# Attention plus top-2 MoE kernel: tile tags used by the rarely taken overflow-block body of the expert phase

A Trainium2 kernel in Tile, reviewed for correctness before it was run.

## The reference

~~~python
import numpy as np
import jax
import jax.numpy as jnp
def _softmax(x, axis=-1):
    return jax.nn.softmax(x, axis=axis)
def _gelu(x):
    return jax.nn.gelu(x, approximate=True)
def _silu(x):
    return jax.nn.silu(x)
def _sigmoid(x):
    return jax.nn.sigmoid(x)
def _layernorm(x, axis=-1, eps=1e-05):
    m = jnp.mean(x, axis=axis, keepdims=True)
    v = jnp.var(x, axis=axis, keepdims=True)
    return (x - m) / jnp.sqrt(v + eps)
def _scatter_add(tgt, idx, src, axis=0):
    return tgt.at[idx].add(src)
def _segment_sum(src, seg, n):
    return jax.ops.segment_sum(src, seg, n)
kernel_name = 'mk_prb_d1_jaxref_r8_73d949'
def setup_inputs(seed: int=0):
    np.random.seed(seed)
    _w = jnp.asarray
    def _L0_attn_setup():
        import jax, jax.numpy as jnp
        import numpy as np
        from math import sqrt
        ROPE_BASE = 6000.0
        def _rope_tables(seq_len, rope_dim, dtype):
            inv_freq = 1.0 / ROPE_BASE ** (jnp.arange(0, rope_dim, 2, dtype=jnp.float32) / rope_dim)
            t = jnp.arange(seq_len, dtype=jnp.float32)
            freqs = jnp.outer(t, inv_freq)
            emb = jnp.concatenate([freqs, freqs], axis=-1)
            return (jnp.cos(emb).astype(dtype), jnp.sin(emb).astype(dtype))
        def _rotate_half(x):
            x1, x2 = jnp.split(x, 2, axis=-1)
            return jnp.concatenate([-x2, x1], axis=-1)
        key = jax.random.key(seed)
        k1, k2, k3 = jax.random.split(key, 3)
        B, S, D = (2, 256, 128)
        H, DK = (16, 64)
        x = jax.random.normal(k1, (B, S, D), dtype=jnp.float32)
        W_qkv = jax.random.normal(k2, (3, H, DK, D), dtype=jnp.float32) * 0.02
        W_o = jax.random.normal(k3, (D, H * DK), dtype=jnp.float32) * 0.02
        return {'x': x, 'W_qkv': W_qkv, 'W_o': W_o}
    _L0_attn_in = _L0_attn_setup()
    def _L0_ffn_setup():
        import jax, jax.numpy as jnp
        import numpy as np
        TOP_K = 2
        key = jax.random.key(seed)
        ks = jax.random.split(key, 5)
        B, T, D, F, E = (2, 256, 128, 512, 8)
        x = jax.random.normal(ks[0], (B, T, D), dtype=jnp.float32)
        router_w = jax.random.normal(ks[1], (D, E + 1), dtype=jnp.float32) * 0.02
        router_b = jax.random.normal(ks[2], (E + 1,), dtype=jnp.float32) * 0.02
        w1 = jax.random.normal(ks[3], (E, D, F), dtype=jnp.float32) * 0.02
        w2 = jax.random.normal(ks[4], (E, F, D), dtype=jnp.float32) * 0.02
        return {'x': x, 'router_w': router_w, 'router_b': router_b, 'w1': w1, 'w2': w2}
    _L0_ffn_in = _L0_ffn_setup()
    _d = {'L0_attn_x': _L0_attn_in['x'], 'L0_attn_W_qkv': _L0_attn_in['W_qkv'], 'L0_attn_W_o': _L0_attn_in['W_o'], 'L0_ffn_router_w': _L0_ffn_in['router_w'], 'L0_ffn_router_b': _L0_ffn_in['router_b'], 'L0_ffn_w1': _L0_ffn_in['w1'], 'L0_ffn_w2': _L0_ffn_in['w2']}
    _x0 = _d['L0_attn_x']
    _d['L0_attn_x'] = jax.random.normal(jax.random.fold_in(jax.random.key(seed), 1), (32, 256, 128), dtype=_x0.dtype)
    del _x0
    return _d
def reference(L0_attn_x, L0_attn_W_qkv, L0_attn_W_o, L0_ffn_router_w, L0_ffn_router_b, L0_ffn_w1, L0_ffn_w2):
    def _L0_attn_ref(x, W_qkv, W_o):
        import jax, jax.numpy as jnp
        import numpy as np
        from math import sqrt
        ROPE_BASE = 6000.0
        def _rope_tables(seq_len, rope_dim, dtype):
            inv_freq = 1.0 / ROPE_BASE ** (jnp.arange(0, rope_dim, 2, dtype=jnp.float32) / rope_dim)
            t = jnp.arange(seq_len, dtype=jnp.float32)
            freqs = jnp.outer(t, inv_freq)
            emb = jnp.concatenate([freqs, freqs], axis=-1)
            return (jnp.cos(emb).astype(dtype), jnp.sin(emb).astype(dtype))
        def _rotate_half(x):
            x1, x2 = jnp.split(x, 2, axis=-1)
            return jnp.concatenate([-x2, x1], axis=-1)
        B, S, D = x.shape
        _, H, DK, _ = W_qkv.shape
        rope_dim = DK // 2
        qkv = jnp.einsum('bsm,qhdm->bqhsd', x, W_qkv)
        cos, sin = _rope_tables(S, rope_dim, x.dtype)
        qk = qkv[:, :2, :, :, :rope_dim]
        qk_rot = qk * cos + _rotate_half(qk) * sin
        qkv = qkv.at[:, :2, :, :, :rope_dim].set(qk_rot)
        Q, K, V = (qkv[:, 0], qkv[:, 1], qkv[:, 2])
        scores = jnp.einsum('bhqd,bhkd->bhqk', Q, K)
        causal = jnp.triu(jnp.ones((S, S), dtype=bool), k=1)
        scores = jnp.where(causal, -jnp.inf, scores) / sqrt(DK)
        attn = jax.nn.softmax(scores, axis=-1)
        out = jnp.einsum('bhqk,bhkd->bhqd', attn, V)
        out = out.transpose(0, 2, 1, 3).reshape(B, S, H * DK)
        return jnp.einsum('bsh,dh->bsd', out, W_o)
    def _L0_ffn_ref(x, router_w, router_b, w1, w2):
        import jax, jax.numpy as jnp
        import numpy as np
        TOP_K = 2
        E = w1.shape[0]
        logits = x @ router_w + router_b
        probs = jax.nn.softmax(logits, axis=-1)
        top_v, top_i = jax.lax.top_k(probs, TOP_K)
        gates = jnp.sum(jax.nn.one_hot(top_i, E + 1, dtype=x.dtype) * top_v[..., None], axis=-2)
        h = jax.nn.gelu(jnp.einsum('btd,edf->ebtf', x, w1), approximate=False)
        y = jnp.einsum('ebtf,efd->ebtd', h, w2)
        out = jnp.einsum('bte,ebtd->btd', gates[..., :E], y) + gates[..., E:] * x
        return out
    x = L0_attn_x
    xn = _layernorm(x, axis=-1)
    x = x + _L0_attn_ref(xn, L0_attn_W_qkv, L0_attn_W_o) + _L0_ffn_ref(xn, L0_ffn_router_w, L0_ffn_router_b, L0_ffn_w1, L0_ffn_w2)
    return x
_drawn_inputs = setup_inputs
def setup_inputs(seed=0):
    import zlib
    import numpy as np
    out = dict(_drawn_inputs(seed))
    spreads = {}
    factors = {'L0_ffn_router_b': 4.64,
     'L0_ffn_w1': 5.693,
     'L0_ffn_w2': 5.602,
     'L0_attn_W_qkv': 2.808,
     'L0_attn_W_o': 2.831}
    for name, (base, spread) in spreads.items():
        noise = np.random.default_rng([zlib.crc32(name.encode()), seed]).standard_normal(out[name].shape)
        drawn = base * np.exp(spread * noise) if base else spread * noise
        out[name] = jnp.asarray(drawn.astype(out[name].dtype))
    for name, factor in factors.items():
        out[name] = (out[name] * factor).astype(out[name].dtype)
    return out
~~~

## The kernel before

This version deadlocked:

~~~text
DeadlockException: Deadlock detected!
Tile xhl2_15555 (needed by I-15556, InstDMACopy from kernel.py::208) is waiting for a slot of tag 'xhl2' (without tag= or offset=, a tile's tag is its name) of pool 'p2' (bufs=2); all of that tag's slots are held by xhl2_14573, xhl2_15044.
Tile xt_15456 (needed by I-15457, InstDMACopy from kernel.py::631) is waiting for a slot of tag 'xt' (without tag= or offset=, a tile's tag is its name) of pool 'p3' (bufs=3); all of that tag's slots are held by xt_14630, xt_14888, xt_15191.
Tile wt_14190 (needed by I-14189, BassTileConditionalBlock from kernel.py::805) is waiting for a slot of tag 'v' of pool 'p2' (bufs=2); only 1 of that tag's slots is held (by v_11096), but this control-flow block can't start until as many are free as its body uses.
If the tiles on a line above must be live at the same time, raise bufs= for their tag or give some of them another tag.
  line 904, in kernel: with tile.TileContext(nc) as tc:
~~~

~~~python
import math
from contextlib import ExitStack
import numpy as np
import concourse.bass as bass
import concourse.tile as tile
from concourse import mybir
from concourse.masks import make_identity
from concourse._compat import with_exitstack
F32 = mybir.dt.float32
F32R = mybir.dt.float32r
BF16 = mybir.dt.bfloat16
I32 = mybir.dt.int32
U32 = mybir.dt.uint32
AF = mybir.ActivationFunctionType
ALU = mybir.AluOpType
AX = mybir.AxisListType
PSUM = bass.MemoryType.PSUM
DRAM = bass.MemoryType.DRAM
P = 128
SEQ = 256
D = 128
H = 16
DK = 64
FF = 512
E = 8
E1 = 9
GT = 512
BLK = 512
BIG = 1.0e30
ROPE_BASE = 6000.0
def n_blocks(ntok):
    return 2 * ntok // BLK + E - 1
@with_exitstack
def tile_attention_moe(
    ctx: ExitStack,
    tc: tile.TileContext,
    x: bass.AP,
    wqk: bass.AP,
    wv: bass.AP,
    wo: bass.AP,
    rw: bass.AP,
    rb: bass.AP,
    w1: bass.AP,
    w2: bass.AP,
    rope: bass.AP,
    mask: bass.AP,
    tri: bass.AP,
    iota: bass.AP,
    out: bass.AP,
):
    nc = tc.nc
    NB_, S_, D_ = x.shape
    NTOK = NB_ * S_
    NT = NTOK // P
    NG = NTOK // GT
    NBLK = n_blocks(NTOK)
    NSLOT = NBLK * BLK
    NROW = NSLOT + NTOK
    NJ = NTOK // BLK
    xf = x.rearrange("b s d -> (b s) d")
    of = out.rearrange("b s d -> (b s) d")
    def grp(ap, g):
        return ap[g * GT : (g + 1) * GT, :].rearrange("(n p) d -> p n d", p=P)
    dram = ctx.enter_context(tc.tile_pool(name="dram", bufs=1, space=DRAM))
    dr3 = ctx.enter_context(tc.tile_pool(name="dr3", bufs=3, space=DRAM))
    cp = ctx.enter_context(tc.tile_pool(name="cp", bufs=1))
    p1 = ctx.enter_context(tc.tile_pool(name="p1", bufs=1))
    p2 = ctx.enter_context(tc.tile_pool(name="p2", bufs=2))
    p3 = ctx.enter_context(tc.tile_pool(name="p3", bufs=3))
    p4 = ctx.enter_context(tc.tile_pool(name="p4", bufs=4))
    p6 = ctx.enter_context(tc.tile_pool(name="p6", bufs=6))
    psA = ctx.enter_context(tc.tile_pool(name="psA", bufs=2, space=PSUM))
    psS = ctx.enter_context(tc.tile_pool(name="psS", bufs=2, space=PSUM))
    psT = ctx.enter_context(tc.tile_pool(name="psT", bufs=2, space=PSUM))
    psO = ctx.enter_context(tc.tile_pool(name="psO", bufs=1, space=PSUM))
    psY = ctx.enter_context(tc.tile_pool(name="psY", bufs=1, space=PSUM))
    xnd = dram.tile([NTOK, D], F32, name="xnd")
    xnt = dram.tile([NG, P, 2, GT], F32, name="xnt")
    accd = dram.tile([NTOK, D], F32, name="accd")
    xg = dram.tile([NROW, D], F32, name="xg")
    wsc = dram.tile([E * P, 4 * FF], F32, name="wsc")
    eps = cp.tile([P, 1], F32, name="eps")
    nc.vector.memset(eps, 1e-5)
    warm = cp.tile([P, 1], F32, name="warm")
    nc.scalar.activation(warm, eps, AF.Sqrt)
    ident = cp.tile([P, P], F32, name="ident")
    make_identity(nc, ident)
    rope_sb = cp.tile([P, 2, SEQ], F32, name="rope_sb")
    mask_sb = cp.tile([P, 384], F32, name="mask_sb")
    cosb = rope_sb[:, 0:1, :].to_broadcast([P, 2, SEQ])
    sinb = rope_sb[:, 1:2, :].to_broadcast([P, 2, SEQ])
    def split(hi, lo, src):
        nc.scalar.copy(hi, src)
        nc.vector.tensor_tensor(out=lo, in0=src, in1=hi.bitcast(F32), op=ALU.subtract)
    def mm3(ps, ah, al, bh, bl, first=True, last=True):
        nc.tensor.matmul(ps, ah, bh, start=first, stop=False)
        nc.tensor.matmul(ps, ah, bl, start=False, stop=False)
        nc.tensor.matmul(ps, al, bh, start=False, stop=last)
    NQK = 2 * 2 * 4 * P
    wqk_h = cp.tile([P, NQK], F32R, name="wqk_h")
    wqk_l = cp.tile([P, NQK], F32R, name="wqk_l")
    wv_h = cp.tile([P, H * DK], F32R, name="wv_h")
    wv_l = cp.tile([P, H * DK], F32R, name="wv_l")
    wo_h = cp.tile([P, 8, P], F32R, name="wo_h")
    wo_l = cp.tile([P, 8, P], F32R, name="wo_l")
    rw_hl = cp.tile([P, 2, 16], F32R, name="rw_hl")
    def load_split(hi, lo, src):
        n = src.shape[1]
        t = p2.tile([P, 1024], F32, tag="wt", name="wtmp")
        nc.sync.dma_start(t[:, :n], src)
        for c in range(0, n, 512):
            d = slice(c, min(n, c + 512))
            split(hi[:, d], lo[:, d], t[:, d])
    def wqk_half(hq):
        c = slice(hq * 1024, (hq + 1) * 1024)
        load_split(wqk_h[:, c], wqk_l[:, c], wqk[:, c])
    rwt = cp.tile([P, 16], F32, name="rwt")
    rbb = cp.tile([P, E1], F32, name="rbb")
    def weights_rest():
        nc.vector.memset(rwt, 0.0)
        nc.sync.dma_start(rwt[:, :E1], rw)
        split(rw_hl[:, 0], rw_hl[:, 1], rwt)
        nc.sync.dma_start(rbb, rb.partition_broadcast(P))
        load_split(wo_h.rearrange("p a b -> p (a b)"), wo_l.rearrange("p a b -> p (a b)"), wo)
    tri_sb = cp.tile([P, P], BF16, name="tri_sb")
    ones_sb = cp.tile([P, P], BF16, name="ones_sb")
    NIO = iota.shape[1]
    iota_sb = cp.tile([P, NIO], F32, name="iota_sb")
    def route_constants():
        trit = p2.tile([P, P], F32, tag="trit", name="trit", bufs=1)
        nc.sync.dma_start(trit, tri)
        nc.vector.tensor_copy(tri_sb, trit)
        nc.vector.memset(ones_sb, 1.0)
        nc.sync.dma_start(iota_sb, iota)
    io_e = iota_sb[:, 0:E1]
    io_blk = iota_sb[:, 16 : 16 + NBLK]
    io_thr = iota_sb[:, 16 + NBLK : 16 + NBLK + NJ]
    io_p = iota_sb[:, NIO - 1 : NIO]
    io_tri = iota_sb[:, NIO - 65 : NIO - 1]
    rstd = cp.tile([P, NT], F32, name="rstd")
    mv = cp.tile([P, NT, 2], F32, name="mv")
    def load_x(g):
        xt = p3.tile([P, 4, D], F32, tag="xt", name="xt")
        nc.sync.dma_start(xt, grp(xf, g))
        return xt
    def moments(g, xt, i0, i1):
        bs = [p4.tile([P, 6], F32, tag="bs", name="bs") for _ in range(i0, i1)]
        for i in range(i0, i1):
            nc.vector.bn_stats(out=bs[i - i0], in_=xt[:, i, :])
        for i in range(i0, i1):
            nc.vector.bn_aggr(out=mv[:, g * 4 + i, :], in_=bs[i - i0])
    def spread(g0, g1):
        sl = slice(g0 * 4, g1 * 4)
        nc.scalar.activation(rstd[:, sl], mv[:, sl, 1], AF.Sqrt, bias=eps)
        nc.vector.reciprocal(rstd[:, sl], rstd[:, sl])
    lg = cp.tile([P, NT, E1], F32, name="lg")
    FIRST, MIDDLE, TURN, LAST = range(4)
    later = {}
    now = [0]
    def after(n, point, f):
        later.setdefault((now[0] + n, point), []).append(f)
    def run(point):
        q = later.pop((now[0], point), [])
        if point == TURN and len(q) > 1:
            later.setdefault((now[0] + 1, point), [])[:0] = q[1:]
            q = q[:1]
        for f in q:
            f()
    def norm(g, xt, xn, i0, i1):
        for i in range(i0, i1):
            t = g * 4 + i
            nc.vector.tensor_scalar(
                out=xn[:, i, :], in0=xt[:, i, :], scalar1=mv[:, t, 0:1], scalar2=rstd[:, t : t + 1],
                op0=ALU.subtract, op1=ALU.mult,
            )
        if i1 == 4:
            nc.sync.dma_start(grp(xnd, g), xn)
    def new_xn():
        return p2.tile([P, 4, D], F32, tag="xn", name="xn")
    def turn_x(xn):
        ps = psA.tile([P, GT], F32, tag="psA", name="ps_xt")
        for i in range(4):
            nc.tensor.transpose(ps[:, i * P : (i + 1) * P], xn[:, i, :], ident)
        return ps
    def keep_x(g, ps):
        hl = p2.tile([P, 2, GT], F32R, tag="xhl", name="xhl")
        split(hl[:, 0, :], hl[:, 1, :], ps)
        nc.sync.dma_start(xnt[g], hl.bitcast(F32))
        return hl
    def logits(hl):
        pl = psA.tile([P, 4, 128], F32, tag="psA", name="ps_lg")
        for i in range(4):
            t = slice(i * P, (i + 1) * P)
            nc.tensor.matmul(pl[:, i, 0:32], hl[:, 0, t], rw_hl.rearrange("p a b -> p (a b)"), start=True, stop=False)
            nc.tensor.matmul(pl[:, i, 0:16], hl[:, 1, t], rw_hl[:, 0], start=False, stop=True)
        return pl
    def keep_logits(g, pl):
        dst = lg[:, g * 4 : g * 4 + 4, :]
        nc.vector.tensor_tensor(out=dst, in0=pl[:, :, 0:E1], in1=rbb.unsqueeze(1).to_broadcast([P, 4, E1]), op=ALU.add)
        nc.vector.tensor_tensor(out=dst, in0=pl[:, :, 16 : 16 + E1], in1=dst, op=ALU.add)
    rope_engine = [nc.gpsimd]
    def proj_steps(g, hq, ready=None):
        st = {}
        def load():
            hl = ready
            if hl is None:
                hl = p2.tile([P, 2, GT], F32R, tag="xhl2", name="xhl2")
                nc.sync.dma_start(hl.bitcast(F32), xnt[g])
            st["hl"] = hl
            st["dq"] = dr3.tile([8, DK, 2, GT], F32, tag="dq", name="dq")
            st["r1"] = p2.tile([P, 2, GT], F32, tag="r1", name="r1")
            st["r2"] = p2.tile([P, 2, GT], F32, tag="r2", name="r2")
            st["n"] = p1.tile([P, 2, 2, GT], F32, tag="nn", name="nn")
            st["qk"] = []
            st["v"] = p2.tile([P, 4, 8 * DK], F32, tag="v", name="v")
        def wcols(q, k):
            c = ((hq * 2 + q) * 4 + k) * P
            return wqk_h[:, c : c + P], wqk_l[:, c : c + P]
        def rot(q, k):
            hl = st["hl"]
            wh, wl = wcols(q, k)
            ps = psA.tile([P, 2, SEQ], F32, tag="psA", name="ps_x")
            mm3(ps, wh, wl, hl[:, 0, :], hl[:, 1, :])
            a = p2.tile([P, 2, SEQ], F32, tag=f"ma{k}", name="ma", bufs=1)
            b = p2.tile([P, 2, SEQ], F32, tag=f"mb{k}", name="mb", bufs=1)
            nc.vector.tensor_tensor(out=a, in0=ps, in1=cosb, op=ALU.mult)
            nc.vector.tensor_tensor(out=b, in0=ps, in1=sinb, op=ALU.mult)
            st["x", k] = (a, b)
            if k == 0:
                return
            (x1c, x1s), (x2c, x2s) = st["x", 0], st["x", 1]
            v = lambda t: t[:, q, :].rearrange("p (a b) -> p a b", a=2)
            eng = rope_engine[0]
            eng.tensor_tensor(out=v(st["r1"]), in0=x1c, in1=x2s, op=ALU.subtract)
            eng.tensor_tensor(out=v(st["r2"]), in0=x2c, in1=x1s, op=ALU.add)
            if q == 1:
                dv = st["dq"].rearrange("h r a b -> h r (a b)")
                f = lambda t: t.rearrange("p a b -> p (a b)")
                nc.sync.dma_start(dv[:, 0:16, :], f(st["r1"]))
                nc.sync.dma_start(dv[:, 16:32, :], f(st["r2"]))
        def keep(k):
            hl = st["hl"]
            for q in range(2):
                wh, wl = wcols(q, 2 + k)
                ps = psA.tile([P, GT], F32, tag="psA", name="ps_n")
                mm3(ps, wh, wl, hl[:, 0, :], hl[:, 1, :])
                nc.scalar.copy(st["n"][:, k, q, :], ps)
            dv = st["dq"].rearrange("h r a b -> h r (a b)")
            nc.sync.dma_start(dv[4 * k : 4 * k + 4, 32:64, :], st["n"][:, k].rearrange("p a b -> p (a b)"))
            src = st["dq"].rearrange("(j w) r a b -> (w r) j a b", w=2)
            for j in (2 * k, 2 * k + 1):
                qk = p6.tile([P, 2, GT], F32, tag="qk", name="qk")
                nc.sync.dma_start(qk, src[:, j])
                st["qk"].append(qk)
        def val(i):
            hl = st["hl"]
            ps = psA.tile([P, 8 * DK], F32, tag="psA", name="ps_v")
            c = slice(hq * 8 * DK, (hq + 1) * 8 * DK)
            t = slice(i * P, (i + 1) * P)
            mm3(ps, hl[:, 0, t], hl[:, 1, t], wv_h[:, c], wv_l[:, c])
            nc.scalar.copy(st["v"][:, i, :], ps)
        steps = [
            lambda: (load(), rot(0, 0)), lambda: rot(0, 1), lambda: (rot(1, 0), val(0)), lambda: (rot(1, 1), val(1)),
            lambda: keep(0), lambda: keep(1), lambda: val(2), lambda: val(3),
        ]
        return st, steps
    G_MIX = 11 * NG // 16
    mixed = {}
    ysum = {}
    class Step:
        pass
    def scores(p):
        qk, t0 = p.st["qk"][p.j], p.b * SEQ
        s = [psS.tile([P, 384], F32, tag="psS", name="ps_s") for _ in range(2)]
        for c in range(2):
            for w in range(2):
                r = slice(w * DK, (w + 1) * DK)
                o = s[w][:, 0:P] if c == 0 else s[w][:, P:384]
                nc.tensor.matmul(
                    o, qk[r, 0, t0 + c * P : t0 + (c + 1) * P], qk[r, 1, t0 : t0 + (c + 1) * P],
                    start=True, stop=True,
                )
        p.s = s
        p.nm = p4.tile([P, 4], F32, tag="nm", name="nm")
        p.sm = p4.tile([P, 4], F32, tag="sm", name="sm")
        p.pr = [p6.tile([P, 384], F32, tag="pr", name="pr") for _ in range(2)]
    COLS = (slice(0, P), slice(P, 384))
    def exps(p, c):
        q = COLS[c]
        for w in range(2):
            k = slice(2 * w + c, 2 * w + c + 1)
            s = p.s[w][:, q]
            nc.vector.tensor_tensor_reduce(
                out=s, in0=s, in1=mask_sb[:, q], scale=-0.125, scalar=3.0e38,
                op0=ALU.add, op1=ALU.min, accum_out=p.nm[:, k],
            )
            nc.scalar.activation(p.pr[w][:, q], s, AF.Exp, bias=p.nm[:, k], scale=-1.0, accum_out=p.sm[:, k])
    def normalise(p, w):
        if w == 0:
            p.rs = p4.tile([P, 4], F32, tag="rs", name="rs")
            nc.vector.reciprocal(p.rs, p.sm)
        for c in range(2):
            e = p.pr[w][:, COLS[c]]
            k = slice(2 * w + c, 2 * w + c + 1)
            nc.vector.tensor_scalar(out=e, in0=e, scalar1=p.rs[:, k], scalar2=None, op0=ALU.mult)
    def flip(p):
        p.pt = []
        for w in range(2):
            pt = psT.tile([P, 384], F32, tag="psT", name="ps_t")
            for c in range(3):
                nc.tensor.transpose(pt[:, c * P : (c + 1) * P], p.pr[w][:, c * P : (c + 1) * P], ident)
            p.pt.append(pt)
    def keep_flip(p):
        p.et = []
        for w in range(2):
            et = p4.tile([P, 384], F32, tag="et", name="et")
            nc.scalar.copy(et, p.pt[w])
            p.et.append(et)
    def mix_in(p):
        st, j, b, t0 = p.st, p.j, p.b, p.b * SEQ
        if b == 0:
            st["o"] = psO.tile([P, GT], F32, tag="psO", name="ps_o")
        p.po = po = st["o"]
        v = st["v"]
        for c in range(2):
            for w in range(2):
                et = p.et[w]
                oo = po[w * DK : (w + 1) * DK, t0 : t0 + SEQ]
                hc = (2 * j + w) * DK
                if c == 0:
                    nc.tensor.matmul(oo, v[:, 2 * b, hc : hc + DK], et[:, 0:SEQ], start=True, stop=False)
                else:
                    nc.tensor.matmul(oo[:, P:], v[:, 2 * b + 1, hc : hc + DK], et[:, SEQ:], start=False, stop=True)
    def keep_high(p):
        p.oh = p2.tile([P, GT], F32R, tag="oh", name="oh")
        nc.scalar.copy(p.oh, p.po)
    def keep_low(p):
        p.ol = p2.tile([P, GT], F32R, tag="ol", name="ol")
        nc.vector.tensor_tensor(out=p.ol, in0=p.po, in1=p.oh.bitcast(F32), op=ALU.subtract)
        after(1, MIDDLE, lambda: project(p.g, p.hq * 4 + p.j, p.oh, p.ol))
    def project(g, c, oh, ol):
        if c == 0:
            ysum[g] = psY.tile([P, GT], F32, tag="psY", name="ps_y")
        mm3(ysum[g], wo_h[:, c, :], wo_l[:, c, :], oh, ol, first=c == 0, last=c == 7)
        if c == 7:
            after(1, FIRST, lambda: keep_y(g))
    def keep_y(g):
        ys = p2.tile([P, GT], F32, tag="ys", name="ys")
        nc.scalar.copy(ys, ysum.pop(g))
        xt = mixed.pop(g) if g >= G_MIX else load_x(g)
        after(1, TURN, lambda: finish(g, ys, xt))
    def finish(g, ys, xt):
        ps = psA.tile([P, 4, P], F32, tag="psA", name="ps_at")
        for i in range(4):
            nc.tensor.transpose(ps[:, i, :], ys[:, i * P : (i + 1) * P], ident)
        def done():
            nc.vector.tensor_tensor(out=xt, in0=xt, in1=ps, op=ALU.add)
            nc.sync.dma_start(grp(of if g >= G_MIX else accd, g), xt)
        after(1, FIRST, done)
    gate = cp.tile([P, NT, 2], F32, name="gate")
    slot = cp.tile([P, 2, NT], I32, name="slot")
    bidx = cp.tile([P, NBLK], I32, name="bidx")
    used = cp.tile([P, 1], I32, name="used")
    zero = cp.tile([P, D], F32, name="zero")
    def zero_step(i):
        def f():
            if i == 0:
                nc.vector.memset(zero, 0.0)
            n = min(8, NROW // P - i * 8)
            ins = nc.sync.dma_start(
                xg[i * 8 * P : (i * 8 + n) * P, :].rearrange("(n p) d -> p n d", p=P),
                zero.unsqueeze(1).to_broadcast([P, n, D]),
            )
            tc.keep_in_program_order(ins)
        return f
    def expert_steps(e):
        st = {}
        def load():
            st["t"] = p2.tile([P, 2, FF], F32, tag="wt", name="ewt")
            nc.sync.dma_start(st["t"][:, 0, :], w1[e])
            nc.sync.dma_start(st["t"][:, 1, :], w2[e])
            st["hl"] = p2.tile([P, 2, 2, FF], F32R, tag="wt", name="ehl")
            after(2, LAST, lambda: half(0))
            after(3, LAST, lambda: half(1))
        def half(i):
            hl = st["hl"]
            nc.scalar.copy(hl[:, 0, i], st["t"][:, i])
            nc.gpsimd.tensor_tensor(
                out=hl[:, 1, i], in0=st["t"][:, i], in1=hl[:, 0, i].bitcast(F32), op=ALU.subtract
            )
            if i == 1:
                nc.sync.dma_start(wsc[e * P : (e + 1) * P, :], hl.bitcast(F32).rearrange("p a b c -> p (a b c)"))
        return [load, None, None]
    rt = {}
    def route_softmax(g0, g1):
        n = (g1 - g0) * 4
        sl = slice(g0 * 4, g1 * 4)
        B3 = [P, n, E1]
        lv = lg[:, sl, :]
        r = p2.tile([P, NT], F32, tag="r_a", name="r_a")
        nc.vector.tensor_reduce(out=r[:, :n], in_=lv, axis=AX.X, op=ALU.max)
        nc.vector.tensor_tensor(out=lv, in0=lv, in1=r[:, :n].unsqueeze(2).to_broadcast(B3), op=ALU.subtract)
        nc.scalar.activation(lv, lv, AF.Exp)
        def second():
            q = p2.tile([P, NT], F32, tag="r_a", name="r_b")
            nc.vector.tensor_reduce(out=q[:, :n], in_=lv, axis=AX.X, op=ALU.add)
            nc.vector.reciprocal(q[:, :n], q[:, :n])
            nc.vector.tensor_tensor(out=lv, in0=lv, in1=q[:, :n].unsqueeze(2).to_broadcast(B3), op=ALU.mult)
        after(1, LAST, second)
    tix = cp.tile([P, 2, NT], F32, name="tix")
    def route_top(g):
        tv = p2.tile([P, 4, 8], F32, tag="r_tv", name="r_tv")
        ti = p2.tile([P, 4, 8], U32, tag="r_ti", name="r_ti")
        for i in range(4):
            pv = lg[:, g * 4 + i, :]
            nc.vector.max(out=tv[:, i, :], in_=pv)
            nc.vector.max_index(out=ti[:, i, :], in_max=tv[:, i, :], in_values=pv)
        sl = slice(g * 4, g * 4 + 4)
        nc.vector.tensor_copy(gate[:, sl, :], tv[:, :, 0:2])
        nc.vector.tensor_copy(tix[:, :, sl], ti[:, :, 0:2].rearrange("p a b -> p b a"))
    def route_steps():
        B3 = [P, NT, E1]
        n3 = NT * E1
        ns = {}
        def view(k, i):
            return ns["big"][k][:, i * n3 : (i + 1) * n3].rearrange("p (a b) -> p a b", b=E1)
        def s0():
            ns["big"] = [p2.tile([P, 4 * FF], F32, tag="wt", name="r_big") for _ in range(2)]
            ns["oh"] = oh = [view(0, 1), view(0, 2)]
            for c in range(2):
                nc.vector.tensor_tensor(
                    out=oh[c], in0=tix[:, c, :].unsqueeze(2).to_broadcast(B3),
                    in1=io_e.unsqueeze(1).to_broadcast(B3), op=ALU.is_equal,
                )
        def s1():
            oh = ns["oh"]
            ns["m"] = p1.tile(B3, BF16, tag="r_m", name="r_m")
            nc.vector.tensor_tensor(out=ns["m"], in0=oh[0], in1=oh[1], op=ALU.add)
        HT = min(32, NT)
        def count(dst, lhs):
            def f():
                for a in range(0, NT, HT):
                    ps = psA.tile([P, HT, E1], F32, tag="psA", name="ps_r")
                    nc.tensor.matmul(ps, lhs, ns["m"][:, a : a + HT, :], start=True, stop=True)
                    nc.vector.tensor_copy(view(*dst)[:, a : a + HT, :], ps)
            return f
        def scan(k, i):
            def f():
                cur = ns.get("cur", view(0, 0))
                nxt = view(1, 1 + i)
                nc.vector.tensor_copy(nxt[:, 0:k, :], cur[:, 0:k, :])
                nc.vector.tensor_tensor(out=nxt[:, k:, :], in0=cur[:, k:, :], in1=cur[:, : NT - k, :], op=ALU.add)
                ns["cur"] = nxt
            return f
        def s2():
            pre, cur, tot = view(1, 0), ns["cur"], view(0, 0)
            nc.vector.tensor_tensor(out=pre, in0=pre, in1=cur, op=ALU.add)
            nc.vector.tensor_tensor(out=pre, in0=pre, in1=tot, op=ALU.subtract)
        def s3():
            cnt = ns["cur"][:, NT - 1, 0:E]
            cmp_ = p1.tile([P, E, NJ], F32, tag="r_cmp", name="r_cmp")
            nc.vector.tensor_tensor(
                out=cmp_, in0=cnt.unsqueeze(2).to_broadcast([P, E, NJ]),
                in1=io_thr.unsqueeze(1).to_broadcast([P, E, NJ]), op=ALU.is_gt,
            )
            nb = p1.tile([P, E], F32, tag="r_nb", name="r_nb")
            nc.vector.tensor_reduce(out=nb, in_=cmp_, axis=AX.X, op=ALU.add)
            c2 = p1.tile([P, E, E], F32, tag="r_c2", name="r_c2")
            nc.vector.tensor_tensor(
                out=c2, in0=nb.unsqueeze(1).to_broadcast([P, E, E]),
                in1=io_tri.rearrange("p (a b) -> p a b", a=E), op=ALU.mult,
            )
            beg = p1.tile([P, E], F32, tag="r_beg", name="r_beg")
            end = p1.tile([P, E], F32, tag="r_end", name="r_end")
            nc.vector.tensor_reduce(out=beg, in_=c2, axis=AX.X, op=ALU.add)
            nc.vector.tensor_tensor(out=end, in0=beg, in1=nb, op=ALU.add)
            base = p1.tile([P, E1], F32, tag="r_base", name="r_base")
            nc.vector.memset(base, float(NSLOT))
            nc.vector.tensor_scalar(out=base[:, 0:E], in0=beg, scalar1=float(BLK), scalar2=None, op0=ALU.mult)
            ns["base"], ns["end"] = base, end
        def s4():
            pre = view(1, 0)
            nc.vector.tensor_tensor(out=pre, in0=pre, in1=ns["base"].unsqueeze(1).to_broadcast(B3), op=ALU.add)
        def s5(c):
            def f():
                oh = ns["oh"][c]
                t0 = p2.tile([P, NT], F32, tag="r_a", name="r_t0")
                nc.vector.tensor_tensor(out=oh, in0=oh, in1=view(1, 0), op=ALU.mult)
                nc.vector.tensor_reduce(out=t0, in_=oh, axis=AX.X, op=ALU.add)
                nc.vector.tensor_copy(slot[:, c, :], t0)
            return f
        def s6():
            be = ns["big"][0][:, 3 * n3 : 3 * n3 + NBLK * E].rearrange("p (a b) -> p a b", b=E)
            nc.vector.tensor_tensor(
                out=be, in0=io_blk.unsqueeze(2).to_broadcast([P, NBLK, E]),
                in1=ns["end"].unsqueeze(1).to_broadcast([P, NBLK, E]), op=ALU.is_ge,
            )
            ej = p1.tile([P, NBLK], F32, tag="r_ej", name="r_ej")
            nc.vector.tensor_reduce(out=ej, in_=be, axis=AX.X, op=ALU.add)
            nc.vector.tensor_scalar(out=ej, in0=ej, scalar1=float(E - 1), scalar2=float(P), op0=ALU.min, op1=ALU.mult)
            nc.vector.tensor_scalar(out=ej, in0=ej, scalar1=io_p, scalar2=None, op0=ALU.add)
            nc.vector.tensor_copy(bidx, ej)
            nc.vector.tensor_copy(used, ns["end"][:, E - 1 : E])
        out_ = [s0, s1, count((1, 0), tri_sb), count((0, 0), ones_sb)]
        k, i = 1, 0
        while k < NT:
            out_.append(scan(k, i))
            k, i = 2 * k, 1 - i
        return out_ + [s2, s3, s4, s5(0), s5(1), s6]
    scattered = []
    row_dep = mybir.DependencyInfo(mybir.DependencyClass.Sync, mybir.DependencyReason.DATA)
    def scatter_steps(g):
        box = {}
        def load():
            box["xn"] = p2.tile([P, 4, D], F32, tag=("xb", "hg")[g % 2], name="xn_g")
            tc.keep_in_program_order(nc.gpsimd.dma_start(box["xn"], grp(xnd, g)))
        def one(i):
            t = g * 4 + i
            for c in range(2):
                ins = nc.gpsimd.indirect_dma_start(
                    out=xg[:, :], out_offset=bass.IndirectOffsetOnAxis(ap=slot[:, c, t : t + 1], axis=0),
                    in_=box["xn"][:, i, :], in_offset=None,
                )
                tc.declare_no_dep(ins.ins, group="scatter", reason="every row of xg is written once")
                tc.add_to_no_dep_group("scatter", ins.ins)
                scattered.append(ins.ins.name)
                tc.keep_in_program_order(ins)
        return load, [lambda i=i: one(i) for i in range(4)]
    def moe(j0, j1, rare=False):
        wts, xbs, hls, hhs, pys = {}, {}, {}, {}, {}
        def fetch(j):
            wt = p2.tile([P, 2, 2, FF], F32R, tag="v" if rare else ("wt", "wt", "v")[j % 3], name="wt")
            wts[j] = wt
            nc.gpsimd.indirect_dma_start(
                out=wt.bitcast(F32).rearrange("p a b c -> p (a b c)"), out_offset=None, in_=wsc[:, :],
                in_offset=bass.IndirectOffsetOnAxis(ap=bidx[:, j : j + 1], axis=0),
            )
        def fetch_x(j):
            xb = p2.tile([P, 4, D], F32, tag="xn" if rare else "xb", name="xb")
            eng = nc.gpsimd if j < 2 or rare else nc.sync
            ins = eng.dma_start(xb, xg[j * BLK : (j + 1) * BLK, :].rearrange("(n p) d -> p n d", p=P))
            if j < 2 or rare:
                tc.keep_in_program_order(ins)
            xbs[j] = xb
            for name in scattered:
                tc.add_manual_dep(ins.ins, name, row_dep, reason="rows of every scatter")
        def turn(j):
            xb = xbs.pop(j)
            ps = psT.tile([P, BLK], F32, tag="psT", name="ps_xb")
            for i in range(4):
                nc.tensor.transpose(ps[:, i * P : (i + 1) * P], xb[:, i, :], ident)
            hl = p2.tile([P, 2, BLK], F32R, tag="xhl", name="xbl")
            split(hl[:, 0], hl[:, 1], ps)
            hls[j] = hl
        def front(j, f):
            wt, hl = wts[j], hls[j]
            fc = slice(f * P, (f + 1) * P)
            pool, tag = ((psA, "psA"), (psS, "psS"))[f % 2]
            ph = pool.tile([P, BLK], F32, tag=tag, name="ps_h")
            mm3(ph, wt[:, 0, 0, fc], wt[:, 1, 0, fc], hl[:, 0, :], hl[:, 1, :])
            hg = p2.tile([P, BLK], F32, tag="hg", name="hg")
            nc.scalar.activation(hg, ph, AF.Gelu)
            hh = p6.tile([P, 2, BLK], F32R, tag="qk", name="hh")
            nc.vector.tensor_copy(hh[:, 0], hg)
            nc.vector.tensor_tensor(out=hh[:, 1], in0=hg, in1=hh[:, 0].bitcast(F32), op=ALU.subtract)
            hhs[j, f] = hh
        def back(j, f):
            wt, hh = wts[j], hhs.pop((j, f))
            fc = slice(f * P, (f + 1) * P)
            if f == 0:
                pool, tag = ((psO, "psO"), (psY, "psY"))[j % 2]
                pys[j] = pool.tile([P, BLK], F32, tag=tag, name="ps_my")
            mm3(pys[j], wt[:, 0, 1, fc], wt[:, 1, 1, fc], hh[:, 0], hh[:, 1], first=f == 0, last=f == 3)
            if f == 3:
                ys = p2.tile([P, BLK], F32, tag="ys", name="mys")
                nc.scalar.copy(ys, pys.pop(j))
                pys[j] = ys
        def store(j):
            ys = pys.pop(j)
            pt = psT.tile([P, 4, P], F32, tag="psT", name="ps_yt")
            for i in range(4):
                nc.tensor.transpose(pt[:, i, :], ys[:, i * P : (i + 1) * P], ident)
            yt = p2.tile([P, 4, D], F32, tag="oh", name="yt")
            nc.scalar.copy(yt, pt)
            nc.sync.dma_start(xg[j * BLK : (j + 1) * BLK, :].rearrange("(n p) d -> p n d", p=P), yt)
        LAG = 3
        last = 4 * (j1 - j0) + LAG + 3
        def start():
            fetch(j0)
            fetch(j0 + 1)
            fetch_x(j0)
            fetch_x(j0 + 1)
        def step(i):
            if i == 0:
                turn(j0)
            if i == 1:
                fetch(j0 + 2)
            j, f = j0 + i // 4, i % 4
            if j < j1:
                if f == 1 and j + 2 < j1:
                    fetch_x(j + 2)
                if f == 1 and j + 1 < j1:
                    turn(j + 1)
                front(j, f)
            k = i - LAG
            if 0 <= k < 4 * (j1 - j0):
                back(j0 + k // 4, k % 4)
                if k % 4 == 3 and j0 + k // 4 + 3 < j1:
                    fetch(j0 + k // 4 + 3)
            k -= 2
            if k >= 0 and k % 4 == 3:
                store(j0 + k // 4)
        def alone(j):
            fetch(j)
            fetch_x(j)
            turn(j)
            for f in range(4):
                front(j, f)
                if f:
                    back(j, f - 1)
            back(j, 3)
            store(j)
        if rare:
            return None, [lambda j=j: alone(j) for j in range(j0, j1)]
        return start, [lambda i=i: step(i) for i in range(last)]
    def combine_steps(g):
        box = {}
        def one(i):
            if i == 0:
                box["ac"] = p3.tile([P, 4, D], F32, tag="xt", name="xt")
                nc.sync.dma_start(box["ac"], grp(xf if g >= G_MIX else accd, g))
            if i % 2 == 0:
                box[i // 2] = p2.tile([P, 2, 2, D], F32, tag=("xb", "hg")[i // 2], name="yy")
            t = g * 4 + i
            for c in range(2):
                ins = nc.gpsimd.indirect_dma_start(
                    out=box[i // 2][:, i % 2, c, :], out_offset=None, in_=xg[:, :],
                    in_offset=bass.IndirectOffsetOnAxis(ap=slot[:, c, t : t + 1], axis=0),
                )
        def add(i):
            ac, yy = box["ac"], box[i // 2]
            t = g * 4 + i
            for c in range(2):
                ins = nc.vector.scalar_tensor_tensor(
                    out=ac[:, i, :], in0=yy[:, i % 2, c, :], scalar=gate[:, t, c : c + 1], in1=ac[:, i, :],
                    op0=ALU.mult, op1=ALU.add,
                )
                tc.keep_in_program_order(ins)
            if i == 3 and g >= G_MIX:
                mixed[g] = ac
            elif i == 3:
                nc.sync.dma_start(grp(of, g), ac)
        return [lambda i=i: one(i) for i in range(4)], [lambda i=i: add(i) for i in range(4)]
    AHEAD = 4
    LATEK = 1
    PLACE = 1
    units = [(g, hq) for g in range(NG) for hq in range(2)]
    sts, todo = {}, []
    with tc.manual_schedule(engines={mybir.EngineType.PE}):
        x0 = load_x(0)
        moments(0, x0, 0, 4)
        spread(0, 1)
        wqk_half(0)
        nc.sync.dma_start(rope_sb, rope)
        xn0 = new_xn()
        norm(0, x0, xn0, 0, 4)
        hl0 = keep_x(0, turn_x(xn0))
        sts[0], steps = proj_steps(*units[0], ready=hl0)
        steps[0]()
        steps[1]()
        load_split(wv_h, wv_l, wv)
        steps[2]()
        nc.sync.dma_start(mask_sb, mask)
        for f in steps[3:]:
            f()
        wqk_half(1)
        sts[1], todo = proj_steps(*units[1], ready=hl0)
        weights_rest()
        keep_logits(0, logits(hl0))
        for f in todo[:AHEAD]:
            f()
        todo = todo[AHEAD:]
        for g in (1, 2):
            moments(g, load_x(g), 0, 4)
        spread(1, 3)
    ctx.enter_context(
        tc.manual_schedule(engines={mybir.EngineType.PE, mybir.EngineType.Activation})
    )
    flow = []
    for u, (g, hq) in enumerate(units):
        for j in range(4):
            for b in range(2):
                p = Step()
                p.u, p.g, p.hq, p.j, p.b = u, g, hq, j, b
                flow.append(p)
    NF = len(flow)
    MID = G_MIX * 16
    flow[MID:MID] = [None] * 3
    def moments_flow(g):
        xt = load_x(g)
        after(2, LAST, lambda: moments(g, xt, 0, 2))
        after(3, LAST, lambda: moments(g, xt, 2, 4))
    def norm_flow(g):
        xt, xn = load_x(g), new_xn()
        def turn():
            ps = turn_x(xn)
            after(1, FIRST, lambda: keep(ps))
        def keep(ps):
            hl = keep_x(g, ps)
            after(1, TURN, lambda: route(hl))
        def route(hl):
            pl = logits(hl)
            after(1, FIRST, lambda: keep_logits(g, pl))
        after(2, LAST, lambda: norm(g, xt, xn, 0, 2))
        after(3, LAST, lambda: norm(g, xt, xn, 2, 4))
        after(4, TURN, turn)
    def at(i):
        return flow[i] if 0 <= i < len(flow) else None
    def tick(i):
        p0, p1_, p2_, p3_ = at(i), at(i - 1), at(i - 2), at(i - 3)
        pair = p3_ is not None and p3_.b == 1
        run(FIRST)
        if pair:
            keep_high(p3_)
        if p2_:
            keep_flip(p2_)
        if p1_:
            normalise(p1_, 0)
        if p0:
            p0.st = sts[p0.u]
            scores(p0)
        if pair:
            keep_low(p3_)
        if p0:
            exps(p0, 0)
        if p1_:
            normalise(p1_, 1)
        if p0:
            exps(p0, 1)
        run(MIDDLE)
        if todo:
            todo.pop(0)()
        if p2_:
            mix_in(p2_)
        if p1_:
            flip(p1_)
        run(TURN)
        run(LAST)
    early = []
    bounds = [1, 3, 6, 10, NG]
    for a, b in zip(bounds, bounds[1:]):
        if a > 1:
            for g in range(a, b):
                early += [lambda g=g: moments_flow(g), None]
            early += [None, None, None]
            early.append(lambda a=a, b=b: spread(a, b))
        for g in range(a, b):
            early += [lambda g=g: norm_flow(g), None]
    early += [None] * 6 + [lambda: route_softmax(0, NG // 2), None, lambda: route_softmax(NG // 2, NG), None, None]
    tops = [lambda g=g: route_top(g) for g in range(NG)]
    early += tops + route_steps()
    rows, loads = [], []
    for g in range(NG):
        load, ones = scatter_steps(g)
        loads.append(load)
        rows += ones
    nrow = 0
    side = sum([expert_steps(e) for e in range(E)], []) + [route_constants] + [zero_step(i) for i in range(-(-NROW // P // 8))]
    late, addq = [], []
    order = list(range(G_MIX))
    for n, g in enumerate(range(G_MIX, NG)):
        order.insert(PLACE + 3 * n, g)
    for g in order:
        fetches, adds = combine_steps(g)
        late += fetches
        addq += adds
    nlate, nadd = 0, 0
    LAGC = 5
    RATE = 1
    NMAIN = NTOK * 2 // BLK + 2
    ROPE = 8
    HEAD, TAIL = (0, 0, 2), 0
    SIDE0 = 20
    i = 0
    while i < len(flow) + 3 or later:
        now[0] = i
        if i == MID:
            while nrow < len(rows):
                if nrow % 4 == 3 and loads:
                    loads.pop(0)()
                rows[nrow]()
                nrow += 1
            start, steps = moe(0, NMAIN)
            start()
        if i == MID + 3:
            while later:
                for point in range(4):
                    run(point)
                steps.pop(0)()
                now[0] += 1
            now[0] = i
            while len(steps) > TAIL:
                steps.pop(0)()
            number = nc.values_load(used[0:1, 0:1], min_val=0, max_val=NBLK)
            with tc.If(number > NMAIN):
                _, body = moe(NMAIN, NBLK, rare=True)
                for f in body:
                    f()
        m = i if i < MID else max(MID, i - 3)
        u, k = divmod(m, 8)
        if i == MID + 3 + ROPE:
            rope_engine[0] = nc.gpsimd
        if k == 0 and 0 < u < len(units) - 1 and not MID <= i < MID + 3:
            sts[u + 1], todo = proj_steps(*units[u + 1])
        tick(i)
        if MID <= i < MID + 3:
            for _ in range(HEAD[i - MID]):
                steps.pop(0)()
        elif i >= MID + 3:
            while steps:
                steps.pop(0)()
        if i < MID and side and i >= SIDE0 and (i % 2 == 0 or i % 4 == 1):
            f = side.pop(0)
            if f:
                f()
        if i < MID:
            if early:
                f = early.pop(0)
                if f:
                    f()
                if not early:
                    rope_engine[0] = nc.vector
                    assert not side
                    for f in loads[:3]:
                        f()
                    loads = loads[3:]
            elif k >= 2:
                for _ in range(RATE):
                    if nrow < len(rows):
                        if nrow % 4 == 3 and loads:
                            loads.pop(0)()
                        rows[nrow]()
                        nrow += 1
        elif i >= MID + 3:
            if k >= LATEK and nlate < len(late):
                late[nlate]()
                nlate += 1
            if nadd < nlate and (nlate - nadd > LAGC or nlate == len(late)):
                addq[nadd]()
                nadd += 1
        i += 1
    while nadd < len(addq):
        if nlate < len(late):
            late[nlate]()
            nlate += 1
        addq[nadd]()
        nadd += 1
_INS = ["x", "wqk", "wv", "wo", "rw", "rb", "w1", "w2", "rope", "mask", "tri", "iota"]
def constants(ntok):
    inv = (1.0 / np.float32(ROPE_BASE) ** (np.arange(0, 32, 2, dtype=np.float32) / np.float32(32))).astype(np.float32)
    ang = np.outer(np.arange(SEQ, dtype=np.float32), inv).astype(np.float32)
    rope = np.stack([np.cos(ang), np.sin(ang)]).astype(np.float32)
    rope = np.ascontiguousarray(np.tile(rope.transpose(2, 0, 1), (8, 1, 1)))
    dm = np.triu(np.full((P, P), -BIG, np.float32), 1)
    mask = np.concatenate([dm, np.zeros((P, P), np.float32), dm], axis=1)
    tri = np.triu(np.ones((P, P), np.float32), 1)
    nblk, nj = n_blocks(ntok), ntok // BLK
    row = np.zeros(16 + nblk + nj + 65, np.float32)
    row[:E1] = np.arange(E1)
    row[16 : 16 + nblk] = np.arange(nblk)
    row[16 + nblk : 16 + nblk + nj] = np.arange(nj) * BLK
    row[16 + nblk + nj : -1] = np.tril(np.ones((E, E), np.float32), -1).ravel()
    iota = np.tile(row, (P, 1)).astype(np.float32)
    iota[:, -1] = np.arange(P)
    return {"rope": rope, "mask": mask, "tri": tri, "iota": iota}
def layout(L0_attn_x, L0_attn_W_qkv, L0_attn_W_o, L0_ffn_router_w, L0_ffn_router_b, L0_ffn_w1, L0_ffn_w2):
    w = np.asarray(L0_attn_W_qkv)
    qk = w[:2].reshape(2, 2, 8, DK, D)
    parts = [qk[:, :, :, 0:16], qk[:, :, :, 16:32], qk[:, :, 0:4, 32:64], qk[:, :, 4:8, 32:64]]
    qk = np.stack([p.reshape(2, 2, P, D) for p in parts], axis=2)
    wqk = qk.transpose(1, 0, 2, 3, 4).reshape(2 * 2 * 4 * P, D).T
    wv = w[2].reshape(H * DK, D).T
    wo = np.asarray(L0_attn_W_o).T.reshape(8, P, D).transpose(1, 0, 2).reshape(P, 8 * D)
    w2 = np.asarray(L0_ffn_w2).reshape(E, 4, P, D).transpose(0, 2, 1, 3).reshape(E, P, 4 * D)
    d = {
        "x": L0_attn_x, "wqk": wqk, "wv": wv, "wo": wo, "rw": L0_ffn_router_w, "rb": L0_ffn_router_b,
        "w1": L0_ffn_w1, "w2": w2,
    }
    d = {k: np.ascontiguousarray(v) for k, v in d.items()}
    d.update(constants(L0_attn_x.shape[0] * L0_attn_x.shape[1]))
    return d
def kernel(**inputs):
    import concourse.bacc as bacc
    from concourse.bass_utils import run_bass_kernel_spmd
    data = layout(**inputs)
    nc = bacc.Bacc("TRN2", target_bir_lowering=False, num_devices=1)
    arrays, args = {}, []
    for name in _INS:
        a = data[name]
        arrays[f"in_{name}"] = a
        args.append(nc.dram_tensor(f"in_{name}", a.shape, mybir.dt.from_np(a.dtype), kind="ExternalInput").ap())
    shape = data["x"].shape
    args.append(nc.dram_tensor("out_0", shape, F32, kind="ExternalOutput").ap())
    with tile.TileContext(nc) as tc:
        tile_attention_moe(tc, *args)
    r = run_bass_kernel_spmd(nc, [arrays], core_ids=[0])
    return r.results[0]["out_0"]
~~~

## The change

The expert phase runs NMAIN blocks unconditionally in the middle of the attention stream, and a conditional body handles any blocks beyond that number. The change makes the conditional body draw its tiles from tags that hold no live tile at that point. Its expert weights come from `wt`, its token rows from `xb`, and its hidden activations from `r1` instead of the attention ring `qk`. The unconditional expert path keeps its tags.

~~~diff
--- before.py
+++ after.py
@@ -528,16 +528,16 @@
         return load, [lambda i=i: one(i) for i in range(4)]
     def moe(j0, j1, rare=False):
         wts, xbs, hls, hhs, pys = {}, {}, {}, {}, {}
         def fetch(j):
-            wt = p2.tile([P, 2, 2, FF], F32R, tag="v" if rare else ("wt", "wt", "v")[j % 3], name="wt")
+            wt = p2.tile([P, 2, 2, FF], F32R, tag="wt" if rare else ("wt", "wt", "v")[j % 3], name="wt")
             wts[j] = wt
             nc.gpsimd.indirect_dma_start(
                 out=wt.bitcast(F32).rearrange("p a b c -> p (a b c)"), out_offset=None, in_=wsc[:, :],
                 in_offset=bass.IndirectOffsetOnAxis(ap=bidx[:, j : j + 1], axis=0),
             )
         def fetch_x(j):
-            xb = p2.tile([P, 4, D], F32, tag="xn" if rare else "xb", name="xb")
+            xb = p2.tile([P, 4, D], F32, tag="xb", name="xb")
             eng = nc.gpsimd if j < 2 or rare else nc.sync
             ins = eng.dma_start(xb, xg[j * BLK : (j + 1) * BLK, :].rearrange("(n p) d -> p n d", p=P))
             if j < 2 or rare:
                 tc.keep_in_program_order(ins)
@@ -559,9 +559,9 @@
             ph = pool.tile([P, BLK], F32, tag=tag, name="ps_h")
             mm3(ph, wt[:, 0, 0, fc], wt[:, 1, 0, fc], hl[:, 0, :], hl[:, 1, :])
             hg = p2.tile([P, BLK], F32, tag="hg", name="hg")
             nc.scalar.activation(hg, ph, AF.Gelu)
-            hh = p6.tile([P, 2, BLK], F32R, tag="qk", name="hh")
+            hh = (p2.tile([P, 2, BLK], F32R, tag="r1", name="hh_r") if rare else p6.tile([P, 2, BLK], F32R, tag="qk", name="hh"))
             nc.vector.tensor_copy(hh[:, 0], hg)
             nc.vector.tensor_tensor(out=hh[:, 1], in0=hg, in1=hh[:, 0].bitcast(F32), op=ALU.subtract)
             hhs[j, f] = hh
         def back(j, f):
~~~

## The check

The check is the build for the chip, then a run in the instruction-level simulator with its race detector on. The run must end, and the outputs must be finite and agree with the reference within bounds. The ways it can end:

A. it passes
B. a data race: two accesses to the same memory (SBUF, PSUM or DRAM) that nothing orders, a PSUM bank conflict among them
C. a semaphore race: a wait that different increments can meet, or an increment or clear that is not ordered with a wait and can change what the wait sees
D. deadlock or hang: instructions wait on each other for ever, whether the build finds the cycle, the simulator stops, or the run times out
E. NaN or inf turns up in an output or on the way
F. wrong values: finite, but they differ from the reference by more than the check allows
G. a read of memory that was never written or still holds another tile's data, or an access out of bounds
H. the build refuses the kernel: no space, an operand or instruction that the hardware rules do not allow, or a check of the builder such as low-precision accumulation
I. the chip stops the program with an error

## The review, before the run

Sizes: NTOK = 8192, NG = 16, NT = 64, NBLK = 39, NMAIN = 34, G_MIX = 11, MID = 176. The conditional body covers blocks 34 to 38 and is traced at i = 179, before that trip's `tick(i)`.

**Slots needed by the `If` block (the highest risk).** The block starts only when each tag has as many free slots as its body uses. Tiles written before the block and read after it on PE or ACT, which `manual_schedule` keeps in code order, are therefore fatal if they leave too few free slots of a tag that its body uses.
- Unit 22 is projected at i = 168..175, and its scores and mixing come after the block. Its one `v` tile and four `qk` tiles stay live across the block.
- The old body wanted both `v` slots, which is the reported deadlock. It also wanted all six `qk` slots. Neither tag is used by the new body.

The tags that are used now:
- `wt`: the last holders are the main blocks, and every main step is popped before the `If`. `r_big` is finished at `s6`, near i = 110. Both slots are free.
- `xb` and `hg`: scatter loads end at MID, and the main tiles are consumed by `turn` and `front`. The combine's `yy` tiles come later in code order.
- `r1`: unit 22 fills it by i = 171 and sends it out with `nc.sync.dma_start(dv[:, 0:16, :], f(st["r1"]))`. Unit 23's first write follows the block.
- `xhl`, `ys`, `oh`: `while later:` drains group 10's project, `keep_y`, `finish` and `done` first. The last main `store` is at step 140 of 142.
- psA, psS, psT, psO, psY: units 20 and 21 are drained, and unit 22 has not yet opened a score, mix or output bank.

**Inside the body.** `hh_r` has two slots. PE order is front 0, front 1, back 0, front 2, back 1, front 3, back 2, back 3. At most two hidden tiles are live, and front 2's tile takes the slot that back 0 frees. ACT order (split, four Gelus, `ys`, `yt`) closes no cycle with this. `wt` and `xb` use one tile per block, so two slots suffice.

**Main expert phase.** With four `qk` slots held, `hh` has two left against LAG = 3. The write of hh(i) waits for back(i-2) at step i+1. PE gets there, because front(i+1) needs only a `ph` bank freed by Gelu(i-3). It is slower but has no cycle. The earlier report also shows only `v_11096` left on that tag, so the `v` tiles of the main phase had been released.

**After the block.** `xt` has three slots.
- Group 11's accumulator is added by i = 193 and popped by `keep_y` at 199. Groups 12 to 15 are added at 207, 221, 234 and 248, against pops at 215, 231, 247 and 263.
- The tightest load is group 10's at i = 248, which waits for `done(14)` at 249. That add does not depend on group 10, so it is a wait and not a cycle.
- The 64 gather steps fit in 70 places.

**DRAM ordering.** `fetch_x` adds a manual dependency on every name in `scattered`. Each store follows its own block's read. Gathers read `xg[:, :]` after the stores, and so transitively after all scatters. Zero fill precedes the scatters, so unused rows are finite. An untaken branch leaves no tile that later code reads.

**Sizes and dtypes.** `hh_r` is [128, 2, 512] F32R, the same bytes as `r1`. `wt` and `xb` already hold these shapes, so SBUF does not grow. `hh_r` is still written through its F32R dtype, by a `tensor_copy` and a subtract.

**Numerics.** The arithmetic is unchanged. `be` ends at column 1728 + 312 = 2040 of 2048. Counts of about 14.5 thousand rows over eight experts suggest roughly 32 or 33 blocks, so the branch is probably not taken. If it is taken, it computes the same formula.

**PSUM accumulation.** By the Trainium skill's page "PSUM — Partial Sum Buffer", a first matmul clears bits over its bank and quadrants. In `mix_in`, b = 1 starts only after b = 0's group has ended, and the two heads use different quadrants.

The place that deserves the least trust is the conditional block's start condition, together with the run-time ordering of this mid-stream layout. The deadlocked build never reached simulation.

Chances: A 76%, B 5%, C 2%, D 10%, E 1%, F 2%, G 2%, H 1%, I 1%.

Forecast: A

## The result

The version passed the check.

## Why

**The held slots.** The earlier build decides this point. Unit 22's steps are popped at i = 168 to 175. Its `v` tile is first written by `val(0)` at i = 170, and its four `qk` tiles by `keep(0)` and `keep(1)` at i = 172 and 173. The conditional block is traced next, at i = 179, ahead of that trip's `tick(i)`. The readers come last: `scores` from i = 179 and `mix_in` from i = 181.

The holder is thus written before the block and read after it. In the old version the block waited for both `v` slots, while the readers of `v_11096` sat on PE behind the block. That is the report's line "only 1 of that tag's slots is held (by v_11096), but this control-flow block can't start until as many are free as its body uses". The `xhl2` and `xt` lines carry higher tile numbers than `wt_14190`, and a PE stopped at the block accounts for them.

**What the new body asks for.** Each of its tags has every slot free at that place.
- `wt`: `while len(steps) > TAIL` with `TAIL = 0` has issued every main step, and `r_big` ended with `s6` at i = 110.
- `xb` and `hg`: the last main tiles are read by `turn(33)` and `front(33, 3)`. The combine's `yy` tiles are traced later, and tiles of one tag are first written in code order.
- `r1`: unit 22's tiles go out through `nc.sync.dma_start(dv[:, 0:16, :], f(st["r1"]))` at i = 171. Unit 23's steps are made only after the block.
- `xhl`, `ys`, `oh` and the PSUM tags: `while later:` drains group 10, and unit 22 has opened no score, mix or output bank yet.

**Small slips.** Each of these is counted and not run.
- With the hidden tiles left on `qk`, the body's twenty tiles would take all six slots, and unit 22 holds four. By this count, moving the weights alone would still deadlock.
- `r1` is safe only because of where the block stands. Emitted at i = 170, between `rot(0, 1)` and `rot(1, 1)`, the block would have found a half-filled `r1` tile that is completed only behind it.

**Inside the body.** PE issues front 0, front 1, back 0, front 2, back 1. The hidden tile of front 2 needs the slot that back 0 frees, and back 0 stands earlier on PE, so no cycle closes. `hh_r` is [128, 2, 512] in a 4-byte dtype, the size of `r1`, and the build found room.

**Main path.** It keeps `hh` on `qk` with two slots left. The write of hh(i) waits for back(i-2), issued at step i+1. No `ph` bank holds PE up before that step, because the one front(i+1) needs is freed by Gelu(i-3). The run ended, which agrees.

**Not settled.** No version with only one of the three edits was run. By count `xn` was free too: its last user starts at i = 66 and is turned at i = 71 (due at 70, put back one trip by `finish(3)`). The move to `xb` is therefore not shown to matter. Nothing shown says whether `number > NMAIN` held in the run. If it did not, the body was scheduled but its arithmetic was not exercised.

## On a chip

No run on a chip is shown. The Trainium skill's page "ScalarE: Activation LUTs" says that functions such as `Exp` and `Sqrt` are piecewise cubics with an error budget per function, so chip values may differ from the reference's in the low bits, and a near tie in the top-2 choice could then pick another expert than the reference does. By the code, the overflow body runs only when the routing needs more than 34 blocks, which a passing run need not have covered.

## The review in hindsight

The forecast was right. The deciding step was listing the tiles written before the block and read after it: "Its one `v` tile and four `qk` tiles stay live across the block." It went beyond the report, which names only `v` for the block, and it checked that `qk` was cleared as well.

One argument was thinner than it looked. For group 10's accumulator load at i = 248 the review says the add in `done(14)` "does not depend on group 10, so it is a wait and not a cycle." The slot is free only after `done` has also issued `nc.sync.dma_start(grp(of if g >= G_MIX else accd, g), xt)`, and that store follows the waiting load in code on the same issuing engine. It is safe because `tc.manual_schedule(engines={mybir.EngineType.PE, mybir.EngineType.Activation})` leaves Sync out, so the ready store can go ahead of the load. The review did not state that condition.

Its hidden-tile argument for the main path also left out the `hg` slots. Gelu(i) waits for hh(i-2), which waits for back(i-4), issued at step i-1, so that chain also runs backwards and closes no cycle.

## What to carry to other kernels

When a conditional block is placed in the middle of a software pipeline, list every tile written before it and read after it, and give the body none of those tags unless the slots left cover its full use. A block waits for as many slots of a tag as its body uses, so a single live tile in a two-slot tag stops a body that uses both slots even though one slot is free. A deadlock report may name only one of the short tags, so count them all before building again.
